# A change to a kernel

A Trainium2 kernel in Tile for eight cores. Each change is traced through the code before it is run; then its result is given, and at the end why.

## The inputs

From the reference program:

~~~python
kernel_name = 'mk_xattn_seq_d2_seqx_r8_9d7c83'
~~~

The reference program's inputs, by name, type and shape, before any split over the cores:

~~~text
x: bfloat16 [32, 64, 128]
ctx_768: bfloat16 [32, 64, 96]
L0_xattn_Wq1: bfloat16 [128, 1024]
L0_xattn_Wk1: bfloat16 [128, 1024]
L0_xattn_Wv1: bfloat16 [128, 1024]
L0_xattn_Wo1: bfloat16 [1024, 128]
L0_xattn_bo1: bfloat16 [128]
L0_xattn_Wq2: bfloat16 [128, 1024]
L0_xattn_Wk2: bfloat16 [96, 1024]
L0_xattn_Wv2: bfloat16 [96, 1024]
L0_xattn_Wo2: bfloat16 [1024, 128]
L0_xattn_bo2: bfloat16 [128]
L0_xattn_Wp: bfloat16 [128, 1024]
L0_xattn_bp: bfloat16 [1024]
L0_xattn_Wf: bfloat16 [512, 128]
L0_xattn_bf: bfloat16 [128]
L0_xattn_g1: bfloat16 [128]
L0_xattn_b1: bfloat16 [128]
L0_xattn_g2: bfloat16 [128]
L0_xattn_b2: bfloat16 [128]
L0_xattn_g3: bfloat16 [128]
L0_xattn_b3: bfloat16 [128]
L1_xattn_Wq: bfloat16 [128, 128]
L1_xattn_bq: bfloat16 [128]
L1_xattn_Wk: bfloat16 [96, 128]
L1_xattn_bk: bfloat16 [128]
L1_xattn_Wv: bfloat16 [96, 128]
L1_xattn_bv: bfloat16 [128]
L1_xattn_Wo: bfloat16 [128, 128]
L1_xattn_bo: bfloat16 [128]
L1_xattn_ln_g: bfloat16 [128]
L1_xattn_ln_b: bfloat16 [128]
L1_xattn_W1: bfloat16 [128, 512]
L1_xattn_b1: bfloat16 [512]
L1_xattn_W2: bfloat16 [512, 128]
L1_xattn_b2: bfloat16 [128]
~~~

## The kernel

This version passes the check below.

~~~python
import concourse.bass as bass
from concourse import mybir
BF = mybir.dt.bfloat16
F32 = mybir.dt.float32
ALU = mybir.AluOpType
ACT = mybir.ActivationFunctionType
AX = mybir.AxisListType
PSUM = bass.MemoryType.PSUM
CORES = ("core_a", "core_b", "hbm")
EPS = 1e-5
def input_shard_spec():
    return {"x": (CORES, None, None), "ctx_768": (CORES, None, None)}
ORDER = """
warm:P 0.0.L1:D 1.0.L1:D 0.0.L2:A 1.0.L2:A 0.0.L3:D prm1:P warm1:P eprm1:D 0.0.TR:P warm1:P 1.0.L3:D 0.0.H:D
1.0.TR:P 0.1.K0:P 1.0.H:A 0.1.Q0:P 0.1.eK0:A 0.1.Q1:P 0.1.eQ0:D 0.1.K1:P 0.1.eQ1:A 1.1.K1:P 1.1.Q0:P 0.1.eK1:D
1.1.eK1:A 1.1.V1:P 0.1.V0:P 1.1.eQ0:D 1.1.eV1:A 1.1.K0:P 0.1.S:P 0.1.eV0:A 1.1.eK0:D 0.1.T:P ctx:P 0.1.M0:D
1.1.Q1:P ectx:A 0.1.V1:P 1.1.eQ1:A 0.1.M1:D k1:P 0.2.K0:P 0.1.eV1:D 0.1.B0:P 0.2.eK0:A 0.1.B1:P ek1:D 1.1.S:P
0.1.X0:A 0.2.V0:P 0.1.X1:A 1.1.M1:D 0.1.U0:P 1.2.K0:P 0.2.eV0:A 0.2.K1:P 1.1.M0:D 0.1.U1:P 0.1.O:P 1.2.eK0:A
0.1.C:D 0.1.Wb:P 0.2.eK1:A 0.1.eO1:D 1.1.T:P 0.1.eO0:A 0.1.R1:P 0.1.R0:P 0.1.N1:D 1.1.B0:P 1.1.B1:P 0.1.N0:D
1.1.X0:A prm2:P 1.2.K1:P eprm2:D 1.1.X1:A 0.1.W0:P pb:D 1.2.eK1:D 1.1.U0:P 0.1.W1:P 1.1.U1:P 1.1.V0:P 0.1.La:D
bw1:P 1.1.C:D 1.1.eV0:A 0.1.L1:D 0.1.xb:D 1.1.R0:P sW1:D 0.1.L2:A ys:D 1.1.O:P ebw1:A 1.1.R1:P 0.1.L3:D
1.1.eO1:D 1.1.eO0:A bq:P 0.1.TR:P 1.2.V0:P 0.1.H:A ebq:D 0.2.V1:P 1.1.N1:D 1.2.V1:P 1.2.eV0:A 1.1.Wb:P 1.1.N0:D
0.2.Q1:P 0.2.eV1:A 0.2.Q0:P 0.2.eQ1:D 1.1.W0:P 0.2.eQ0:A WT:P 1.1.W1:P 1.2.eV1:A 0.2.S:P 1.1.La:D eWT:A 0.2.T:P
1.1.L1:D 0.2.M0:D 1.1.L2:A WW:P 0.2.M1:D 1.1.xb:A v1:P eWW:A 0.2.B0:P 1.1.L3:D ev1:D 0.2.B1:P 0.2.X0:A 1.1.TR:P
1.1.H:D 0.2.X1:A 0.2.U0:P 1.2.Q0:P 1.2.Q1:P 1.2.eQ0:D 0.2.O:P 1.2.eQ1:A 0.2.U1:P 0.2.eO1:D 0.2.Wb:P 0.2.eO0:A
1.2.S:P 0.2.C:D 1.2.T:P 1.2.M0:D 0.2.R0:P 0.2.R1:P 1.2.M1:D 1.2.B0:P 0.2.N0:D 1.2.X0:A 1.2.B1:P 0.2.N1:D
1.2.X1:A 1.2.U0:P 0.2.W0:P 0.2.W1:P PG1:A 1.2.U1:P 1.2.O:P 0.2.La:D 1.2.C:D 0.2.L1:D 0.2.xb:D 0.2.L2:G
0.3.GAb:P 1.2.eO1:D 1.2.eO0:A 1.2.R1:P 1.2.R0:P 0.2.L3:D 1.2.N1:D 0.3.AAb:P 1.2.N0:D 0.2.TR:P 1.2.Wb:P 0.2.H:A
1.2.W0:P 1.2.W1:P 0.3.GA:P 1.2.La:D 0.3.AA:P 0.3.G0:A 0.3.XT:P 1.2.L1:D 1.2.xb:D 0.3.G1:A 1.3.GAb:P 1.2.L2:G
0.3.eXT:D 0.3.Y0:D 1.3.XT:P 1.3.AAb:P 1.3.eXT:D 0.3.Xb:P 1.2.L3:D 0.3.X0_:P 0.3.Y1:D 1.2.TR:P 1.2.H:D 0.3.X1_:P
1.3.GA:P 0.3.eQ:A 1.3.AA:P 1.3.G0:A 0.3.T0:P 1.3.G1:A 0.3.T1:P 1.3.Y0:D 1.3.Xb:P 0.3.S1:P PE1:A 1.3.Y1:D
0.3.S0:P 0.3.M1:D 1.3.X0_:P 1.3.X1_:P 0.3.M0:D 1.3.eQ:A 0.3.B1:P 1.3.S0:P 0.3.X1:A 0.3.B0:P 1.3.M0:D 1.3.S1:P
0.3.X0:A 1.3.T0:P 1.3.M1:D 1.3.T1:P 1.3.B0:P 0.3.O0:P 1.3.X0:A 1.3.B1:P 0.3.O1:P 1.3.X1:A 1.3.O0:P wh1:P
0.3.rc:D 0.3.on:D PG2:A 1.3.O1:P 0.3.TO:P wh3:P 1.3.rc:D 0.3.eT:D 1.3.on:D 0.3.OP:P 1.3.TO:P wh3:P 0.3.La:D
1.3.eT:A 0.3.L1:D 0.3.xb:A 1.3.OP:P 0.3.L2:G 0.3.HPb0:P 0.3.LA:D 0.3.HPb1:P 1.3.La:D 0.3.TA:P wh1:P 1.3.L1:D
1.3.xb:A 0.3.eTA:D 1.3.HPb0:P 1.3.L2:G 1.3.LA:D 0.3.RT:P 1.3.HPb1:P 0.3.H:D 1.3.TA:P 1.3.eTA:A 1.3.RT:P
0.3.HP0:P 0.3.HP1:P 1.3.H:D 0.3.PR:P 0.3.J0:A 0.3.J1:A 1.3.HP1:P 0.3.Y20:P 1.3.HP0:P 1.3.J1:A 0.3.Y21:P
1.3.PR:P 1.3.J0:A 0.3.ey:D 1.3.Y20:P 1.3.Y21:P 1.3.ey:A
"""
def kernel(tc, ins, outs):
    nc = tc.nc
    out = outs[0][:, :, :].rearrange("b s d -> (b s) d")
    I = ins
    x_in = I["x"][:, :, :].rearrange("b s d -> (b s) d").rearrange("(t p) d -> p t d", p=128)
    c_in = I["ctx_768"][:, :, :].rearrange("b s d -> (b s) d").rearrange("(t p) d -> p t d", p=128)
    PE, AC, DV = mybir.EngineType.PE, mybir.EngineType.Activation, mybir.EngineType.DVE
    with (
        tc.tile_pool(name="w", bufs=1) as wp,
        tc.tile_pool(name="a", bufs=1) as ap,
        tc.tile_pool(name="t", bufs=2) as tp,
        tc.tile_pool(name="ps", bufs=6, space=PSUM) as pb,
        tc.tile_pool(name="pss", bufs=2, space=PSUM) as psm,
        tc.manual_schedule(engines={PE, AC, DV}),
    ):
        p1r = wp.tile([2, 128], BF, name="p1r")
        for i, key in enumerate(("g1", "b1")):
            nc.scalar.dma_start(out=p1r[i : i + 1, :], in_=I["L0_xattn_" + key][:].unsqueeze(0))
        nc.scalar.preload_act_table_set("natural_log_exp_and_others")
        def load(shape, src, nm, eng=nc.sync):
            t = wp.tile(shape, BF, name=nm)
            eng.dma_start(out=t[:], in_=src)
            return t
        def w2(key, r, c, nm):
            return load([r, c], I[key][:, :], nm)
        def wch(key, n, nm):
            return load([128, n, 128], I[key][:, :].rearrange("(c p) d -> p c d", p=128), nm)
        def row(t, r, off, key):
            n = I[key].shape[0]
            nc.sync.dma_start(out=t[r : r + 1, off : off + n], in_=I[key][:].unsqueeze(0))
        ident = wp.tile([128, 128], BF, name="ident")
        wz = wp.tile([128, 512], BF, name="wz")
        nc.vector.memset(wz[:], 0.0)
        p2r = wp.tile([8, 128], BF, name="p2r")
        br = wp.tile([128, 2176], BF, name="br")
        nc.vector.memset(br[:], 0.0)
        BO = {}
        off = 0
        for key, n in (("L0_xattn_bo1", 128), ("L0_xattn_bo2", 128), ("L0_xattn_bp", 1024), ("L0_xattn_bf", 128), ("L1_xattn_bo", 128), ("L1_xattn_b1", 512), ("L1_xattn_b2", 128)):
            BO[key] = off
            off += n
        def brow(key):
            row(br, 0, BO[key], key)
        xs0 = load([128, 2, 128], x_in, "x0")
        nc.gpsimd.memset(ident[:], 0.0)
        nc.gpsimd.affine_select(out=ident[:], in_=ident[:], compare_op=ALU.not_equal, fill=1.0, base=0, pattern=[[-1, 128]], channel_multiplier=1)
        Wq1 = w2("L0_xattn_Wq1", 128, 1024, "Wq1")
        Wk1 = w2("L0_xattn_Wk1", 128, 1024, "Wk1")
        ctx = load([128, 2, 96], c_in, "ctx")
        Wk2 = w2("L0_xattn_Wk2", 96, 1024, "Wk2")
        Wv1 = w2("L0_xattn_Wv1", 128, 1024, "Wv1")
        Wv2 = w2("L0_xattn_Wv2", 96, 1024, "Wv2")
        Wk = wp.tile([97, 128], BF, name="Wk")
        nc.sync.dma_start(out=Wk[0:96, :], in_=I["L1_xattn_Wk"][:, :])
        row(Wk, 96, 0, "L1_xattn_bk")
        Wo1 = wch("L0_xattn_Wo1", 8, "Wo1")
        Wv = wp.tile([97, 128], BF, name="Wv")
        nc.sync.dma_start(out=Wv[0:96, :], in_=I["L1_xattn_Wv"][:, :])
        row(Wv, 96, 0, "L1_xattn_bv")
        nc.gpsimd.dma_start(out=br[0:1, BO["L0_xattn_bo1"] : BO["L0_xattn_bo1"] + 128], in_=I["L0_xattn_bo1"][:].unsqueeze(0))
        for i, key in enumerate(("L0_xattn_g2", "L0_xattn_b2", "L0_xattn_g3", "L0_xattn_b3", "L1_xattn_ln_g", "L1_xattn_ln_b", "L1_xattn_bq", "L0_xattn_bf")):
            nc.gpsimd.dma_start(out=p2r[i : i + 1, :], in_=I[key][:].unsqueeze(0))
        Wq2 = w2("L0_xattn_Wq2", 128, 1024, "Wq2")
        Wo2 = wch("L0_xattn_Wo2", 8, "Wo2")
        brow("L0_xattn_bo2")
        Wp = w2("L0_xattn_Wp", 128, 1024, "Wp")
        brow("L0_xattn_bp")
        Wf = wch("L0_xattn_Wf", 4, "Wf")
        brow("L0_xattn_bf")
        Wq = w2("L1_xattn_Wq", 128, 128, "Wq")
        Wo = w2("L1_xattn_Wo", 128, 128, "Wo")
        brow("L1_xattn_bo")
        W1 = w2("L1_xattn_W1", 128, 512, "W1")
        brow("L1_xattn_b1")
        W2 = wch("L1_xattn_W2", 4, "W2")
        brow("L1_xattn_b2")
        epst = wp.tile([128, 1], F32, name="epst")
        nc.vector.memset(epst[:], EPS)
        ind = wp.tile([128, 2], BF, name="ind")
        nc.vector.memset(ind[:], 0.0)
        nc.vector.memset(ind[0:64, 0:1], 1.0)
        nc.vector.memset(ind[64:128, 1:2], 1.0)
        e0 = wp.tile([128, 128], BF, name="e0")
        nc.vector.memset(e0[:], 0.0)
        nc.vector.memset(e0[0:1, :], 1.0)
        ctxT = ap.tile([97, 256], BF, name="ctxT")
        nc.vector.memset(ctxT[96:97, :], 1.0)
        kmask = wp.tile([128, 16], F32, name="kmask")
        nc.gpsimd.memset(kmask[:], 1.0)
        nc.gpsimd.affine_select(out=kmask[:], in_=kmask[:], compare_op=ALU.is_ge, fill=0.0, base=0, pattern=[[-8, 16]], channel_multiplier=1)
        nc.gpsimd.affine_select(out=kmask[:], in_=kmask[:], compare_op=ALU.is_ge, fill=0.0, base=7, pattern=[[8, 16]], channel_multiplier=-1)
        v1 = ap.tile([128, 4, 8, 2, 9], BF, name="v1")
        nc.gpsimd.memset(v1[:], 0.0)
        nc.gpsimd.memset(v1[0:64, :, :, 0, 8:9], 1.0)
        nc.gpsimd.memset(v1[64:128, :, :, 1, 8:9], 1.0)
        def big(nm, dt=F32):
            return pb.tile([128, 512], dt, name=nm, tag="b")
        def small(nm, shape, dt=F32):
            return psm.tile(shape, dt, name=nm, tag="s")
        mm = nc.tensor.matmul
        def scopy(o, i):
            nc.scalar.copy(o, i)
        def vcopy(o, i):
            nc.vector.tensor_copy(o, i)
        prm = wp.tile([128, 10], F32, name="prm")
        G1, B1, G2, B2, G3, B3, G4, B4, BQ = [prm[:, i : i + 1] for i in range(9)]
        BFF = prm[:, 9:10]
        RS = "3"
        X = {}
        STEP = {}
        cp = {"A": scopy, "D": vcopy}
        def step(name):
            def reg(f):
                STEP[name] = f
                return f
            return reg
        def tmp(nm, shape, dt=BF):
            X["count"] = X.get("count", 0) + 1
            return ap.tile(shape, dt, name=f"{nm}_{X['count']}")
        def par_rows(par):
            return slice(64 * par, 64 * par + 64)
        def bn(src, nm, st=None):
            st = st or tmp("st" + nm, [128, 6], F32)
            nc.vector.bn_stats(st[:, 0:6], src)
            mv = tmp("mv" + nm, [128, 2], F32)
            nc.vector.bn_aggr(mv[:], st[:])
            return mv
        RB = ap.tile([128, 4, 2, 4, 2], BF, name="RB")
        ones = wp.tile([128, 128], BF, name="ones")
        nc.gpsimd.memset(ones[:], 1.0)
        ys = [ap.tile([128, 128], BF, name=f"y{p}") for p in range(2)]
        mhalf = wp.tile([128, 1], F32, name="mhalf")
        nc.gpsimd.memset(mhalf[:], -0.5)
        stats = {}
        for q in ("0.2.", "1.2.", "0.3.", "1.3."):
            stats[q] = ap.tile([128, 9], F32, name="st" + q.replace(".", "_"))
            nc.gpsimd.memset(stats[q][:, 6:8], 0.0)
            nc.gpsimd.memset(stats[q][:, 8:9], 128 * 1e-5)
        def rstd(mv, nm, e="A"):
            rs = tmp("rs" + nm, [128, 1], F32)
            rq = tmp("rq" + nm, [128, 1], BF if nm == "t" else F32)
            if e == "G":
                nc.gpsimd.tensor_tensor(rq[:], mv[:, 1:2], mhalf[:], ALU.pow)
                return rq
            nc.scalar.activation(rs[:], mv[:, 1:2], ACT.Ln, bias=epst[:])
            nc.scalar.activation(rq[:], rs[:], ACT.Exp, scale=-0.5)
            return rq
        def bn_steps(q, src):
            def la(e):
                X[q + "st"] = st = stats.get(q) or tmp("st", [128, 6], F32)
                nc.vector.bn_stats(st[:, 0:6], X[q + src][:])
            def l1(e):
                X[q + "mv"] = mv = tmp("mv", [128, 2], F32)
                nc.vector.bn_aggr(mv[:], X[q + "st"][:])
            STEP[q + "La"], STEP[q + "L1"] = la, l1
        def ln_rest(q, src, g, b):
            def l3(e):
                X[q + "xn"] = xn = tmp("xn", [128, 128])
                nc.vector.tensor_scalar(xn[:], src(), X[q + "mv"][:, 0:1], X[q + "rq"][:], ALU.subtract, ALU.mult)
            def tr(e):
                X[q + "tr"] = t = small("tr", [128, 128], BF)
                nc.tensor.transpose(t[:], X[q + "xn"][:], ident[:])
            def h(e):
                X[q + "h"] = hT = tmp("hT", [128, 128])
                if e == "D":
                    nc.vector.tensor_scalar(hT[:], X[q + "tr"][:], g, b, ALU.mult, ALU.add)
                else:
                    nc.scalar.activation(hT[:], X[q + "tr"][:], ACT.Identity, scale=g, bias=b)
            STEP[q + "L3"], STEP[q + "TR"], STEP[q + "H"] = l3, tr, h
        def ln_t(q):
            def la(e):
                X[q + "xa"] = xa = tmp("xa", [128, 128])
                nc.vector.tensor_scalar(xa[:], X[q + "xb"][:], X[q + "mv"][:, 0:1], None, ALU.subtract)
            def ta(e):
                X[q + "ta"] = t = small("ta", [128, 128], BF)
                nc.tensor.transpose(t[:], X[q + "xa"][:], ident[:])
            def eta(e):
                X[q + "xcT"] = t = tmp("xcT", [128, 128])
                cp[e](t[:], X[q + "ta"][:])
            def rt(e):
                X[q + "rt"] = t = small("rt", [128, 128], BF)
                nc.tensor.transpose(t[:], X[q + "rq"][:].broadcast_to([128, 128]), ident[:])
            def h(e):
                X[q + "h"] = hT = tmp("hT", [128, 128])
                nc.vector.tensor_tensor(hT[:], X[q + "xcT"][:], X[q + "rt"][:], ALU.mult)
            for k, f in (("LA", la), ("TA", ta), ("eTA", eta), ("RT", rt), ("H", h)):
                STEP[q + k] = f
        @step("ctx")
        def _(e):
            X["ct"] = ct = small("ct", [96, 256], BF)
            for t in range(2):
                nc.tensor.transpose(ct[:, 128 * t : 128 * t + 128], ctx[:, t, :], ident[:])
        @step("ectx")
        def _(e):
            scopy(ctxT[0:96, :], X["ct"][:])
        def params(nm, rows, n, at):
            def a(e):
                X[nm] = t = small("tpr", [128, n], BF)
                nc.tensor.transpose(t[:], rows[:], ident[0:n, 0:n])
            def b(e):
                vcopy(prm[:, at : at + n], X[nm][:])
            STEP[nm], STEP["e" + nm] = a, b
        params("prm1", p1r, 2, 0)
        params("prm2", p2r, 8, 2)
        Wps = wp.tile([128, 1024], BF, name="Wps")
        W1s = wp.tile([128, 512], BF, name="W1s")
        for nm, o, w, gain in (("sWp", Wps, Wp, G3), ("sW1", W1s, W1, G4)):
            STEP[nm] = lambda e, o=o, w=w, gain=gain: nc.vector.tensor_scalar(o[:], w[:], gain, None, ALU.mult)
        @step("pb")
        def _(e):
            X["pb"] = t = tmp("pb", [128, 8])
            vcopy(t[:], prm[:, 2:10])
        def bias_row(nm, W, c0, col, at):
            def a(e):
                X[nm] = t = big(nm)
                mm(t[:], X["pb"][:, col : col + 1].broadcast_to([128, 128]), W[:, c0 : c0 + 512], start=True, stop=False)
                mm(t[:], e0[:], br[:, at : at + 512], start=False, stop=True)
            def b(e):
                cp[e](br[0:1, at : at + 512], X[nm][0:1, :])
            STEP[nm], STEP["e" + nm] = a, b
        bias_row("bp0", Wp, 0, 3, BO["L0_xattn_bp"])
        bias_row("bp1", Wp, 512, 3, BO["L0_xattn_bp"] + 512)
        bias_row("bw1", W1, 0, 5, BO["L1_xattn_b1"])
        km = ap.tile([128, 4, 8, 2, 64], BF, name="km")
        @step("k1")
        def _(e):
            X["k1"] = t = small("k1ps", [128, 256])
            mm(t[:], Wk[:], ctxT[:], start=True, stop=True)
        @step("ek1")
        def _(e):
            k1 = ap.tile([128, 256], BF, name="k1")
            vcopy(k1[:], X["k1"][:])
            for j in range(8):
                for par in range(2):
                    h = 2 * j + par
                    nc.gpsimd.tensor_scalar(km[:, :, j, par, :], k1[:].rearrange("p (b k) -> p b k", b=4), kmask[:, h : h + 1], None, ALU.mult)
        @step("v1")
        def _(e):
            X["v1"] = t = small("v1ps", [128, 4, 64])
            Wvr = Wv[:, :].rearrange("p (j a d) -> p a j d", a=2, d=8)
            for b in range(4):
                for par in range(2):
                    mm(t[par_rows(par), b, :].rearrange("p (j d) -> p j d", j=8), ctxT[:, 64 * b : 64 * b + 64], Wvr[:, par], start=True, stop=True)
        @step("ev1")
        def _(e):
            for par in range(2):
                r = par_rows(par)
                vcopy(v1[r, :, :, par, 0:8], X["v1"][r].rearrange("p b (j d) -> p b j d", j=8))
        ysum = wp.tile([128, 128], BF, name="ysum")
        nc.gpsimd.memset(ysum[:], 0.0)
        @step("ys")
        def _(e):
            t = tmp("ys", [1, 128], F32)
            row_ = lambda key: br[0:1, BO[key] : BO[key] + 128]
            nc.vector.tensor_tensor(t[:], row_("L1_xattn_b2"), row_("L1_xattn_bo"), ALU.add)
            nc.vector.tensor_tensor(ysum[0:1, :], t[:], row_("L0_xattn_bf"), ALU.add)
        @step("WT")
        def _(e):
            X["WT"] = t = small("wt", [128, 4, 128], BF)
            for c in range(4):
                nc.tensor.transpose(t[:, c, :], Wf[:, c, :], ident[:])
        @step("eWT")
        def _(e):
            X["WfT"] = t = tmp("WfT", [128, 4, 128])
            cp[e](t[:], X["WT"][:])
        @step("WW")
        def _(e):
            X["WWp"] = t = big("ww")
            for c in range(4):
                mm(t[:, 128 * c : 128 * c + 128], X["WfT"][:, c, :], Wq[:], start=True, stop=True)
        @step("eWW")
        def _(e):
            X["WW"] = t = tmp("WW", [128, 4, 128])
            cp[e](t[:].rearrange("p c d -> p (c d)"), X["WWp"][:])
        @step("bq")
        def _(e):
            X["bqp"] = t = small("bq", [128, 1])
            mm(t[:], Wq[:], X["pb"][:, 7:8], start=True, stop=True)
        @step("ebq")
        def _(e):
            X["BQ"] = t = tmp("bq2", [128, 1], F32)
            nc.vector.tensor_tensor(t[:], X["bqp"][:], BQ, ALU.add)
        def heads(q, nm, W, rhs):
            X[q + nm] = None
            def make(h):
                def a(e):
                    X[q + nm + "p" + str(h)] = ps = big(nm + "p")
                    for j in range(4):
                        c = 4 * h + j
                        mm(ps[:, 128 * j : 128 * j + 128], W[:, 128 * c : 128 * c + 128], rhs(), start=True, stop=True)
                def b(e):
                    if X[q + nm] is None:
                        X[q + nm] = tmp(nm, [128, 8, 128])
                    cp[e](X[q + nm][:, 4 * h : 4 * h + 4, :], X[q + nm + "p" + str(h)][:].rearrange("p (j t) -> p j t", j=4))
                STEP[q + nm + str(h)], STEP[q + "e" + nm + str(h)] = a, b
            make(0)
            make(1)
        def values(q, W, hT):
            X[q + "V"] = None
            def make(h):
                cs = slice(512 * h, 512 * h + 512)
                def a(e):
                    X[q + "Vp" + str(h)] = ps = big("Vp")
                    mm(ps[:], hT(), W[:, cs], start=True, stop=True)
                def b(e):
                    if X[q + "V"] is None:
                        X[q + "V"] = tmp("V", [128, 1024])
                    cp[e](X[q + "V"][:, cs], X[q + "Vp" + str(h)][:])
                STEP[q + "V" + str(h)], STEP[q + "eV" + str(h)] = a, b
            make(0)
            make(1)
        def softmax_steps(q, scale, by_par):
            X[q + "n"] = X[q + "P"] = None
            def make(h):
                def m(e):
                    if X[q + "n"] is None:
                        X[q + "n"] = tmp("nm", [128, 8, 2])
                    n, S = X[q + "n"], X[q + "S"][h][:]
                    if by_par:
                        o, i = n[:, :, h], S.rearrange("p (j k) -> p j k", j=8)
                    else:
                        o, i = n[:, 4 * h : 4 * h + 4, :], S.rearrange("p (j a k) -> p j a k", a=2, j=4)
                    nc.vector.tensor_reduce(o, i, axis=AX.X, op=ALU.max, negate=True)
                def bc(e):
                    n, ST = X[q + "n"], X[q + "T"][h]
                    if by_par:
                        for j in range(8):
                            for b in range(2):
                                r = par_rows(b)
                                mm(ST[r, 64 * j : 64 * j + 64], n[:, j, h : h + 1].broadcast_to([128, 64]), ident[:, r], start=False, stop=True, skip_group_check=True)
                        return
                    for jj in range(4):
                        j = 4 * h + jj
                        for par in range(2):
                            mm(ST[par_rows(par), 128 * jj : 128 * jj + 128], n[:, j, par : par + 1].broadcast_to([128, 64]), ident[:], start=False, stop=True, skip_group_check=True)
                def ex(e):
                    if X[q + "P"] is None:
                        X[q + "P"] = tmp("P", [128, 8, 128] if not by_par else [128, 2, 512])
                    P = X[q + "P"]
                    o = P[:, h, :] if by_par else P[:, 4 * h : 4 * h + 4, :].rearrange("p j t -> p (j t)")
                    nc.scalar.activation(o, X[q + "T"][h][:], ACT.Exp, scale=scale)
                STEP[q + f"M{h}"], STEP[q + f"B{h}"], STEP[q + f"X{h}"] = m, bc, ex
            make(0)
            make(1)
        def attention(q, K, Wo_t, bo, resid, g, b_):
            QK = lambda: (X[q + "Q"], K())
            @step(q + "S")
            def _(e):
                X[q + "S"] = S = [big("S") for _ in range(2)]
                QT, KT = QK()
                for j in range(8):
                    for b in range(2):
                        for par in range(2):
                            r, tk = par_rows(par), par_rows(b)
                            mm(S[par][tk, 64 * j : 64 * j + 64], QT[r, j, tk], KT[r, j, tk], start=True, stop=True)
            @step(q + "T")
            def _(e):
                X[q + "T"] = ST = [big("T") for _ in range(2)]
                QT, KT = QK()
                for j in range(8):
                    for b in range(2):
                        for par in range(2):
                            r, tk = par_rows(par), par_rows(b)
                            mm(ST[par][tk, 64 * j : 64 * j + 64], KT[r, j, tk], QT[r, j, tk], start=(j == 0), stop=False, skip_group_check=True)
            softmax_steps(q, 0.125, True)
            def make(h):
                def u(e):
                    if q + "sm" not in X:
                        X[q + "sm"] = small("sm", [128, 2, 4, 2])
                    for jp in range(4):
                        mm(X[q + "sm"][:, h, jp, :], X[q + "P"][:, h, 128 * jp : 128 * jp + 128], ind[:], start=True, stop=True)
                def eo(e):
                    X[q + f"Os{h}"] = Os = tmp(f"Os{h}", [128, 512])
                    cp[e](Os[:], X[q + f"O{h}"][:])
                def rr(e):
                    X[q + f"R{h}"] = R = big("R", BF)
                    for jp in range(4):
                        for par in range(2):
                            nc.tensor.transpose(R[par_rows(par), 128 * jp : 128 * jp + 128], X[q + "rb"][:, par, jp, h : h + 1].broadcast_to([128, 64]), ident[:])
                def nn(e):
                    if q + "On" not in X:
                        X[q + "On"] = tmp("On", [128, 8, 2, 64])
                    v = lambda t: t.rearrange("p (j t) -> p j t", j=8)
                    nc.vector.tensor_tensor(X[q + "On"][:, :, h, :], v(X[q + f"R{h}"][:]), v(X[q + f"Os{h}"][:]), ALU.mult)
                def w(e):
                    for jj in range(4):
                        j = 4 * h + jj
                        mm(X[q + "xo"][:], X[q + "On"][:, j].rearrange("p b t -> p (b t)"), Wo_t[:, j, :], start=False, stop=(h == 1 and jj == 3))
                for k, f in (("U", u), ("eO", eo), ("R", rr), ("N", nn), ("W", w)):
                    STEP[q + k + str(h)] = f
            make(0)
            make(1)
            @step(q + "C")
            def _(e):
                X[q + "rb"] = RB[:, 2 * int(q[0]) + int(q[2]) - 1]
                with nc.allow_low_precision(reason="softmax denominators feed a bf16 matmul"):
                    nc.vector.reciprocal(X[q + "rb"], X[q + "sm"][:])
            @step(q + "O")
            def _(e):
                O = [big("O") for _ in range(2)]
                X[q + "O0"], X[q + "O1"] = O
                V, P = X[q + "V"], X[q + "P"]
                for j in range(8):
                    for par in range(2):
                        for b in range(2):
                            k, c0 = par_rows(b), 64 * (2 * j + par)
                            mm(O[b][par_rows(par), 64 * j : 64 * j + 64], V[k, c0 : c0 + 64], P[k, par, 64 * j : 64 * j + 64], start=True, stop=True)
            @step(q + "Wb")
            def _(e):
                X[q + "xo"] = xo = small("xo", [128, 128])
                mm(xo[:], e0[:], br[:, BO[bo] : BO[bo] + 128], start=True, stop=False)
                mm(xo[:], ident[:], resid(), start=False, stop=False)
            bn_steps(q, "xo")
            @step(q + "L2")
            def _(e):
                X[q + "rq"] = rstd(X[q + "mv"], "t" if q[2] in RS else "", e)
            @step(q + "xb")
            def _(e):
                X[q + "xb"] = xb = tmp("xb", [128, 128])
                cp[e](xb[:], X[q + "xo"][:])
            if q[2] in RS:
                ln_t(q)
            else:
                ln_rest(q, lambda: X[q + "xb"][:], g, b_)
        def ff_steps(name, q, W, hT, lo, bo):
            def fb(e):
                X[q + name] = ps = big(name)
                for c in range(4):
                    f = BO[bo] + lo + 128 * c
                    mm(ps[:, 128 * c : 128 * c + 128], br[:, f : f + 128], e0[:], start=(c == 0), stop=False, skip_group_check=True)
            def fm(e):
                for c in range(4):
                    f = lo + 128 * c
                    mm(X[q + name][:, 128 * c : 128 * c + 128], W[:, f : f + 128], hT(), start=False, stop=True, skip_group_check=True)
            STEP[q + name + "b"], STEP[q + name] = fb, fm
        def ff_halves(q, W, hT, bo):
            def make(h):
                def fb(e):
                    X[q + f"HP{h}"] = ps = big("HP")
                    for c in range(2):
                        f = BO[bo] + 256 * h + 128 * c
                        mm(ps[:, 128 * c : 128 * c + 128], br[:, f : f + 128], e0[:], start=(c == 0), stop=False, skip_group_check=True)
                def fm(e):
                    for c in range(2):
                        f = 256 * h + 128 * c
                        mm(X[q + f"HP{h}"][:, 128 * c : 128 * c + 128], W[:, f : f + 128], hT(), start=False, stop=True, skip_group_check=True)
                STEP[q + f"HPb{h}"], STEP[q + f"HP{h}"] = fb, fm
            make(0)
            make(1)
        def tail(p):
            q, a2 = f"{p}.3.", f"{p}.2."
            ff_steps("GA", q, Wps if "2" in RS else Wp, lambda: X[a2 + "h"][:], 512, "L0_xattn_bp")
            ff_steps("AA", q, Wps if "2" in RS else Wp, lambda: X[a2 + "h"][:], 0, "L0_xattn_bp")
            ff_halves(q, W1s if "3" in RS else W1, lambda: X[q + "h"][:], "L1_xattn_b1")
            def make(h):
                cs = slice(256 * h, 256 * h + 256)
                def g(e):
                    X[q + f"gs{h}"] = gs = tmp(f"gs{h}", [128, 256])
                    nc.scalar.activation(gs[:], X[q + "GA"][:, cs], ACT.Gelu)
                def y(e):
                    X[q + f"u{h}"] = u = tmp(f"u{h}", [128, 2, 128])
                    nc.vector.tensor_tensor(u[:].rearrange("p c t -> p (c t)"), X[q + "AA"][:, cs], X[q + f"gs{h}"][:], ALU.mult)
                def xx(e):
                    for c in range(2):
                        mm(X[q + "qp"][:], X["WW"][:, 2 * h + c, :], X[q + f"u{h}"][:, c, :], start=False, stop=(h == 1 and c == 1))
                def s(e):
                    X.setdefault(q + "S", [None, None])[h] = S = big("S")
                    for b in range(2):
                        mm(S[par_rows(b), :], X[q + "Q"][:, par_rows(b)], km[:, 2 * p + b, 4 * h : 4 * h + 4, :, :].rearrange("p j a k -> p (j a k)"), start=True, stop=True)
                def st(e):
                    X.setdefault(q + "T", [None, None])[h] = ST = big("T")
                    for jj in range(4):
                        for b in range(2):
                            c = 128 * jj + 64 * b
                            mm(ST[:, c : c + 64], km[:, 2 * p + b, 4 * h + jj, :, :].rearrange("p a k -> p (a k)"), X[q + "Q"][:, par_rows(b)], start=(jj == 0 and b == 0), stop=False, skip_group_check=True)
                def o(e):
                    if q + "o3" not in X:
                        X[q + "o3"] = small("o3", [128, 8, 18])
                    for j in range(4 * h, 4 * h + 4):
                        for b in range(2):
                            mm(X[q + "o3"][par_rows(b), j, :], X[q + "P"][:, j, par_rows(b)], v1[:, 2 * p + b, j, :, :].rearrange("p a d -> p (a d)"), start=True, stop=True)
                def jg(e):
                    X[q + f"hs{h}"] = hs = tmp(f"hs{h}", [128, 2, 128])
                    nc.scalar.activation(hs[:].rearrange("p c t -> p (c t)"), X[q + f"HP{h}"][:, 0:256], ACT.Gelu)
                def y2(e):
                    for c in range(2):
                        mm(X[q + "yp"][:], X[q + f"hs{h}"][:, c, :], W2[:, 2 * h + c, :], start=False, stop=(h == 1 and c == 1))
                for k, f in (("G", g), ("Y", y), ("S", s), ("T", st), ("O", o), ("J", jg), ("Y2", y2)):
                    STEP[q + k + str(h)] = f
                STEP[q + f"X{h}_"] = xx
            make(0)
            make(1)
            @step(q + "XT")
            def _(e):
                X[q + "xt"] = t = small("xt", [128, 128], BF)
                nc.tensor.transpose(t[:], X[a2 + "xb"][:], ident[:])
            @step(q + "eXT")
            def _(e):
                X[q + "x2T"] = t = tmp("x2T", [128, 128])
                cp[e](t[:], X[q + "xt"][:])
            @step(q + "Xb")
            def _(e):
                X[q + "qp"] = qp = small("qp", [128, 128])
                mm(qp[:], Wq[:], X[q + "x2T"][:], start=True, stop=False)
            @step(q + "eQ")
            def _(e):
                X[q + "Q"] = t = tmp("Q3", [128, 128])
                if e == "D":
                    nc.vector.tensor_scalar(t[:], X[q + "qp"][:], X["BQ"][:], None, ALU.add)
                else:
                    nc.scalar.activation(t[:], X[q + "qp"][:], ACT.Identity, bias=X["BQ"][:])
            softmax_steps(q, 8.0**-0.5, False)
            @step(q + "rc")
            def _(e):
                X[q + "rc"] = rc = tmp("rc", [128, 16, 1], F32)
                nc.vector.reciprocal(rc[:], X[q + "o3"][:].rearrange("p j (a d) -> p (j a) d", a=2)[:, :, 8:9])
            @step(q + "on")
            def _(e):
                X[q + "on"] = on = tmp("on3", [128, 16, 8])
                nc.vector.tensor_tensor(on[:], X[q + "o3"][:].rearrange("p j (a d) -> p (j a) d", a=2)[:, :, 0:8], X[q + "rc"][:].broadcast_to([128, 16, 8]), ALU.mult)
            @step(q + "TO")
            def _(e):
                X[q + "to"] = t = small("tro", [128, 128], BF)
                nc.tensor.transpose(t[:], X[q + "on"][:].rearrange("p h d -> p (h d)"), ident[:])
            @step(q + "eT")
            def _(e):
                X[q + "oT"] = t = tmp("oT", [128, 128])
                cp[e](t[:], X[q + "to"][:])
            @step(q + "OP")
            def _(e):
                bo = BO["L1_xattn_bo"]
                X[q + "op"] = op = small("op", [128, 128])
                mm(op[:], e0[:], br[:, bo : bo + 128], start=True, stop=False)
                mm(op[:], X[q + "oT"][:], Wo[:], start=False, stop=True)
            bn_steps(q, "op")
            @step(q + "L2")
            def _(e):
                X[q + "rq"] = rstd(X[q + "mv"], "t" if q[2] in RS else "", e)
            if "3" in RS:
                @step(q + "xb")
                def _(e):
                    X[q + "xb"] = t = tmp("ob", [128, 128])
                    cp[e](t[:], X[q + "op"][:])
                ln_t(q)
            else:
                ln_rest(q, lambda: X[q + "op"][:], G4, B4)
            @step(q + "PR")
            def _(e):
                X[q + "yp"] = yp = small("yp", [128, 128])
                mm(yp[:], e0[:], ysum[:], start=True, stop=False)
                mm(yp[:], ident[:], X[a2 + "xb"][:], start=False, stop=False)
                for c in range(4):
                    mm(yp[:], X[q + f"u{c // 2}"][:, c % 2, :], Wf[:, c, :], start=False, stop=False)
                mm(yp[:], X[q + "oT"][:], Wo[:], start=False, stop=False)
            @step(q + "ey")
            def _(e):
                X[q + "y"] = y = ys[int(q[0])]
                cp[e](y[:], X[q + "yp"][:])
        for p in range(2):
            s = str(p)
            toks = slice(128 * p, 128 * p + 128)
            STEP[s + ".0.L1"] = lambda e, p=p, s=s: X.__setitem__(s + ".0.mv", bn(xs0[:, p, :], "0"))
            STEP[s + ".0.L2"] = lambda e, s=s: X.__setitem__(s + ".0.rq", rstd(X[s + ".0.mv"], "0"))
            ln_rest(s + ".0.", lambda p=p: xs0[:, p, :], G1, B1)
            q1, q2 = s + ".1.", s + ".2."
            h0 = lambda s=s: X[s + ".0.h"][:]
            cT = lambda toks=toks: ctxT[0:96, toks]
            heads(q1, "Q", Wq1, h0)
            heads(q1, "K", Wk1, h0)
            values(q1, Wv1[:, :], h0)
            attention(q1, lambda q=q1: X[q + "K"], Wo1, "L0_xattn_bo1", lambda p=p: xs0[:, p, :], G2, B2)
            heads(q2, "Q", Wq2, lambda q=q1: X[q + "h"][:])
            heads(q2, "K", Wk2, cT)
            values(q2, Wv2[:, :], cT)
            attention(q2, lambda q=q2: X[q + "K"], Wo2, "L0_xattn_bo2", lambda q=q1: X[q + "xb"][:], G3, B3)
            tail(p)
        for nm, tab in (("PG1", "gelu_and_others"), ("PE1", "natural_log_exp_and_others"), ("PG2", "gelu_and_others")):
            STEP[nm] = lambda e, tab=tab: nc.scalar.preload_act_table_set(tab)
        def warm(n, cols):
            t = big("warm")
            for _ in range(n):
                mm(t[:, 0:cols], wz[:, 0:128], wz[:, 0:cols], start=True, stop=True)
        STEP["warm"] = lambda e: warm(7, 512)
        STEP["warm1"] = lambda e: warm(1, 256)
        for n in range(1, 5):
            STEP[f"wm{n}"] = lambda e, n=n: warm(n, 512)
        for n in range(1, 10):
            STEP[f"wh{n}"] = lambda e, n=n: warm(n, 256)
        for tok in ORDER.split():
            nm, e = tok.split(":")
            STEP[nm](e)
            if nm == "1.3.G0":
                flat = RB[:].rearrange("p a b c d -> p (a b c d)")
                cl = ap.tile([128, 64], BF, name="cl")
                ne = ap.tile([128, 64], BF, name="ne")
                nc.gpsimd.tensor_scalar(cl[:], flat, 2.0**-64, None, ALU.is_ge)
                nc.gpsimd.tensor_scalar(ne[:], flat, 2.0**64, None, ALU.is_le)
                nc.gpsimd.tensor_tensor(ne[:], ne[:], cl[:], ALU.mult)
            if nm == "1.3.O1":
                fp = small("fl", [128, 64])
                mm(fp[:], ones[:], ne[:], start=True, stop=True)
            if nm == "1.3.rc":
                fi = ap.tile([128, 1], mybir.dt.int32, name="fi")
                nc.vector.tensor_reduce(fi[:], fp[:], axis=AX.X, op=ALU.min)
        bad = nc.values_load(fi[0:1, 0:1], skip_runtime_bounds_check_because="only compared with a constant")
        with tc.If(bad < 128):
            nc.vector.memset(ys[0][:], 0.0)
        every = [[ap.tile([16, 8, 4, 128], BF, name=f"every{p}{c}") for c in range(2)] for p in range(2)]
        o5 = out.rearrange("(r h c p t) f -> h c p r (t f)", h=2, c=2, p=16, t=4)
        with tc.collective(replica_groups=[list(range(8))], shared_outs=[e[:] for ev in every for e in ev], sems=4) as cc:
            for p, T in ((0, "0"), (1, "1")):
                for c in range(2):
                    cc.remote_dma_broadcast_einops(every[p][c][:], X[T + ".3.y"][64 * c : 64 * c + 64, :], remote_sem=cc.sems[2 * p + c], repeat="R (p t) f -> S p R t f", sizes={"t": 4})
            for p, T in ((0, "0"), (1, "1")):
                for c in range(2):
                    cc.wait_inc(cc.sems[2 * p + c], 16, acquire=[every[p][c][:]])
        for p, T in ((0, "0"), (1, "1")):
            for c in range(2):
                nc.sync.dma_start(out=o5[p, c], in_=every[p][c][:].rearrange("p r t f -> p r (t f)"))
~~~

## The check

Each version is built for the chip and then run in the instruction-level simulator with its race detector on. The run must end, and the outputs must be finite and agree with the reference within bounds. A version can fail by a data race, a semaphore race, a deadlock, NaN or inf, wrong values, a read of memory that it has not written, or a refusal by the build. The simulator fills memory that was never written with NaN and refuses most reads of bytes that still belong to an earlier tile. Tile gives a tile its slot at its first write; tiles of one tag take their slots in the order in which the code first writes them, while other ready work may be reordered; a deadlock over slots is found when the kernel is built.

## Change 1, to the kernel above

~~~diff
--- before.py
+++ after.py
@@ -643,7 +643,15 @@
                 nc.vector.tensor_reduce(fi[:], fp[:], axis=AX.X, op=ALU.min)
         bad = nc.values_load(fi[0:1, 0:1], skip_runtime_bounds_check_because="only compared with a constant")
         with tc.If(bad < 128):
-            nc.vector.memset(ys[0][:], 0.0)
+            for k in ("0.1.sm", "1.1.sm", "0.2.sm", "1.2.sm"):
+                X.pop(k)
+            for p in "01":
+                for k in ("1.On", "2.On", "3.m"):
+                    X.pop(f"{p}.{k}", None)
+            for tok in ORDER.split():
+                nm, e = tok.split(":")
+                if nm[0] in "01" or nm in ("PG1", "PE1", "PG2"):
+                    STEP[nm](e)
         every = [[ap.tile([16, 8, 4, 128], BF, name=f"every{p}{c}") for c in range(2)] for p in range(2)]
         o5 = out.rearrange("(r h c p t) f -> h c p r (t f)", h=2, c=2, p=16, t=4)
         with tc.collective(replica_groups=[list(range(8))], shared_outs=[e[:] for ev in every for e in ev], sems=4) as cc:
~~~

### Trace

1. The diff in order. The `memset` of `ys[0]` inside `tc.If(bad < 128)` goes away. Four `sm` keys are popped from `X`; `On` keys and keys `0.3.m` and `1.3.m` are popped with a default. Then all steps whose names begin with 0 or 1, plus three table preloads, are traced again inside the If. This touches tags "b" (6 PSUM slots) and "s" (2 slots), new `ap` tiles, `RB`, `stats`, `ys`.

2. Are the four strict pops safe? `u` stores `X[q + "sm"]` for q = 0.1., 1.1., 0.2., 1.2., and ORDER holds U0 and U1 for each. All four keys exist, so no KeyError arises. The second trace's `u` then makes a fresh small tile. `0.1.On`, `0.2.On` and their partners exist too.

3. Which state does the second trace find already filled? Guards of the kind "make it only if absent" are: `if X[q + nm] is None` (Q, K), `X[q + "V"] is None`, `X[q + "n"] is None`, `X[q + "P"] is None`, `q + "sm" not in X`, `q + "On" not in X`, and `q + "o3" not in X`. Q, K, V, n and P are SBUF tiles from `tmp`, each with its own name in `ap`. Rewriting them lengthens their lives but takes no shared slot. Each is fully rewritten before its readers in the repeated order, e.g. `0.1.eK0`, `0.1.eK1` before `0.1.S`.

4. The `S` and `T` lists of the tail use `setdefault(...)[h] = big(...)`, which creates new tiles on the second pass. The attention `S`, `T`, `O`, `R`, `xo` and the tail's `GA`, `AA`, `qp`, `to`, `op`, `yp`, `HP` are assigned unconditionally. Their first-pass tiles gain no later accessor.

5. Does any pop cover `o3`? The loop forms `0.1.On`, `0.2.On`, `0.3.m`, and the same for 1. No code writes a key `0.3.m`; the `None` default hides that. `X["0.3.o3"]` and `X["1.3.o3"]` therefore survive. In the repeat, `0.3.O0` runs `if q + "o3" not in X`, finds it, and issues `mm(X[q + "o3"][...])` on the first-pass tile. `0.3.rc` and `0.3.on` then read it, and the same happens for 1.

6. What does that do to slots? The tile comes from `psm`, tag "s", `bufs=2`. A tile's release depends on all its accessors, now including the matmuls and the `rc`/`on` reads inside the If. Each of the two o3 tiles thus holds its slot until the If.

7. Running tag "s" through the end of the first pass: `0.3.qp` is read by `0.3.eQ` and `1.3.qp` by `1.3.eQ`, freeing both slots. `0.3.O0` first-writes `0.3.o3` (slot one). `1.3.O0` first-writes `1.3.o3` (slot two). Next `0.3.rc`, `0.3.on`, `1.3.O1`. After `1.3.O1` the code runs `fp = small("fl", [128, 64])` with `mm(fp[:], ones[:], ne[:], ...)`, the next first write of tag "s". Before the change, `0.3.o3` was finished after `0.3.on`, so `fl` took its slot. Now neither tile can be released.

8. Can the If be reached first? `bad` is loaded from `fi`, the reduction of `fp`. The If therefore needs `fl`, `fl` needs a slot, and a slot needs the If's accesses. Even without that data edge, `TO`, `OP`, `TA`, `RT` and `PR` of the first pass all need tag "s" slots, and TensorE's order is fixed by `manual_schedule`. Reordering does not break the cycle.

9. Remaining places, briefly. Is there SBUF room? New `tmp` tiles on the second pass are mainly Os (2 x 1024 B) and On (2048 B) for four attentions, about 16 KiB, plus 256 to 512 B pieces. Weights and first-pass tiles stay near 114 KiB, well below about 208 KiB. `stats` columns 0 to 5 are overwritten by `bn_stats`, and 6 to 8 keep their constants. Engines and operands in the repeated steps match the first trace, with GpSimd's `L2` using SBUF only. `WW`, `BQ`, `km`, `v1`, `ctxT` are not rewritten and stay valid. The preloads PG1, PE1, PG2 repeat in order, though the repeat opens with the gelu set active and Ln/Exp steps; whether a load is placed there is not shown, and the cycle comes before it.

10. Weighing. The stale `o3` keys make both tag-"s" slots wait on work behind `fl`, on every schedule and whatever the data. This is met during scheduling at build, ahead of any numerical question. The forecast is a deadlock over slots. A lesser possibility is that the builder reports the late use of the old tile as a refusal of another kind.

Verdict before the run: it deadlocks (chance of passing: 6 in 100).

### Result

The version deadlocked.

~~~text
concourse.bass_interp.DeadlockException: Deadlock detected!
Tile fl_1483 (needed by I-1484, InstMatmult from kernel.py::640) is waiting for a slot of tag 's' of pool 'pss' (bufs=2); all of that tag's slots are held by o3_1431, o3_1459.
If the tiles on a line above must be live at the same time, raise bufs= for their tag or give some of them another tag.
Core 0, ins I-1486, InstMatmult from kernel.py::563 deadlocked waiting for instruction I-1484, InstMatmult from kernel.py::640 to start in instruction I-1486
Core 0, ins I-1488, InstMatmult from kernel.py::621 deadlocked waiting for instruction I-1486, InstMatmult from kernel.py::563 to start in instruction I-1488
Core 0, ins I-1489, InstMatmult from kernel.py::621 deadlocked waiting for instruction I-1488, InstMatmult from kernel.py::621 to start in instruction I-1489
Core 0, ins I-1490, InstMatmult from kernel.py::621 deadlocked waiting for instruction I-1489, InstMatmult from kernel.py::621 to start in instruction I-1490
Core 0, ins I-1494, InstTensorReduce from kernel.py::643 deadlocked waiting for instruction I-1484, InstMatmult from kernel.py::640 to complete in instruction I-1494
Core 0, ins I-1496, InstTensorCopy from kernel.py::143 deadlocked waiting for instruction I-1486, InstMatmult from kernel.py::563 to complete in instruction I-1496
Core 0, ins I-1496, InstTensorCopy from kernel.py::143 deadlocked waiting for instruction I-1494, InstTensorReduce from kernel.py::643 to start in instruction I-1496
Core 0, ins I-1496, InstTensorCopy from kernel.py::143 deadlocked waiting for instruction I-1484, InstMatmult from kernel.py::640 to start in instruction I-1496
Core 0, ins I-1498, InstTensorTensor from kernel.py::559 deadlocked waiting for instruction I-1496, InstTensorCopy from kernel.py::143 to start in instruction I-1498
Core 0, ins I-1500, InstMatmult from kernel.py::572 deadlocked waiting for instruction I-1486, 
~~~

## Trying a fix

Steps 5 to 7 found this: `fl_1483` waits for tag 's' while `o3_1431` and `o3_1459` hold both slots, because the pop loop names `3.m` where the guard of `o` tests `o3`. Popping `3.o3` gives the repeat its own tiles and ends the old ones at `on`.

~~~diff
--- before.py
+++ after.py
@@ -647,5 +647,5 @@
                 X.pop(k)
             for p in "01":
-                for k in ("1.On", "2.On", "3.m"):
+                for k in ("1.On", "2.On", "3.o3"):
                     X.pop(f"{p}.{k}", None)
             for tok in ORDER.split():
~~~

With `0.3.o3` and `1.3.o3` popped, `0.3.on` again ends the first tile, so `fl` gets its slot as in the passing kernel. Inside the If the PSUM tiles follow the old order with fewer between them. The `every` tiles add 32 KiB that step 9 leaves out; the total stays below 208 KiB. What remains is the unproved handling of such a large If and of its table sets, a modest risk. Chance of passing: 83 in 100.

The patched version passed the check.

The run confirms that with `3.o3` popped the slots suffice and the build completes; the patched version was not run on a chip. The patch cures the fault, orders nothing extra and gives up no part of the change. The pass does not show whether the arm under `bad < 128` was executed, so the repeat's values and its table sets are not proven by it.

## Why change 1 failed

A slot of a rotating tag is free only after every traced access of its tile, those inside a later If included. The message gives the holders, the waiter and the wait of the reduction into `fi` for the matmul into `fl`; the edges that close the cycle, from `fi` to the If and from the If's accesses to the two slots, are in the code. In the kernel before the change the If held only the `memset` of `ys[0]`, so `0.3.o3` ended at `0.3.on` and `fl` could take its slot.

On a chip. The build stops while the instructions are being ordered, so no program exists and nothing reaches a chip.

The trace in hindsight. Step 5 decided it by finding that the popped `3.m` names nothing and `o3` survives; steps 6 to 8 followed the two slots to `fl`.

Step 9's space account leaves out the four `every` tiles, 8 x 4 x 128 x 2 = 8192 bytes each, 32768 in all. That changes nothing for the cycle, and the patched version was built with them.

Step 9's doubt about the table set at the start of the repeat is not settled by the failing run. The patched version adds no preload there and passes, which shows that the check accepts it so, but not what a chip that took the branch would compute.

Step 10's lesser possibility, a refusal of another kind, is ruled out by the deadlock report.

To carry over. When a change traces steps a second time inside an If, list every guard of the form "make the tile only if its key is absent". Where the tile sits in a rotating tag, check that its key is really reset, or that nothing needed to reach the If needs its slot. A tile of such a tag, in PSUM or SBUF, that the repeat still accesses cannot give up its slot before its last access there, and the If's own condition may need the slot. A tile with a slot of its own, such as Q or K here, may be kept if the repeat rewrites it before reading it.
